# A change to a kernel

A Trainium2 kernel in raw Bass. Each change is traced through the code before it is run; then its result is given, and at the end why.

## The inputs

From the reference program:

~~~python
kernel_name = 'mk_decoder_preln_d2_seqx_r8_9a8519'
~~~

The reference program's inputs, by name, type and shape:

~~~text
x: float32 [16, 256, 128]
ctx_1024: float32 [16, 64, 128]
L0_attn_Wq: float32 [128, 1024]
L0_attn_Wk: float32 [128, 1024]
L0_attn_Wv: float32 [128, 1024]
L0_attn_Wo: float32 [1024, 128]
L0_attn_bo: float32 [128]
L0_xattn_W_lin: float32 [256, 128]
L0_xattn_b_lin: float32 [128]
L0_xattn_W_gate: float32 [256, 128]
L0_xattn_b_gate: float32 [128]
L0_ffn_ln_gamma: float32 [128]
L0_ffn_ln_beta: float32 [128]
L0_ffn_router_w: float32 [128, 8]
L0_ffn_gate_up_w: float32 [8, 128, 1024]
L0_ffn_down_w: float32 [8, 512, 128]
L0_ffn_shared_gate_up_w: float32 [128, 256]
L0_ffn_shared_down_w: float32 [128, 128]
L1_attn_qkv_w: float32 [384, 128]
L1_attn_qkv_b: float32 [384]
L1_attn_out_w: float32 [128, 128]
L1_attn_out_b: float32 [128]
L1_xattn_w_q: float32 [128, 128]
L1_xattn_w_kv: float32 [256, 128]
L1_xattn_w_out: float32 [128, 128]
L1_xattn_b_out: float32 [128]
L1_ffn_gate_w: float32 [128, 8]
L1_ffn_wg: float32 [8, 128, 64]
L1_ffn_wu: float32 [8, 128, 64]
L1_ffn_wd: float32 [8, 64, 128]
L1_ffn_sg: float32 [128, 128]
L1_ffn_su: float32 [128, 128]
L1_ffn_sd: float32 [128, 128]
~~~

## The kernel

This version passes the check below. Parts that the changes do not touch are left out, as marked.

~~~python
from contextlib import ExitStack
import numpy as np
import concourse.bass as bass
from concourse import mybir
F32 = mybir.dt.float32
F32R = mybir.dt.float32r
BF16 = mybir.dt.bfloat16
I32 = mybir.dt.int32
ALU = mybir.AluOpType
ACT = mybir.ActivationFunctionType
AX = mybir.AxisListType
P = 128
B = 16
S = 256
D = 128
L = 64
H = 16
T = B * S
NT = T // P
BT = S // P
DH0 = 64
PAIRS = H // 2
E = 8
F0 = 512
CAUSAL = P + 2 * P
# ... lines 26 to 40 left out
    def sem(self, name):
        self.sems.append(self.nc.alloc_semaphore(f"{self.tag}_{name}"))
        return self.sems[-1]
# ... lines 44 to 46 left out
class LayerNorm:
    def __init__(self, ph, g, tag, keep_rows=False, source=None, scale=None, shift=None):
        self.g, self.keep_rows = g, keep_rows
        self.source, self.scale, self.shift = g.x if source is None else source, scale, shift
# ... lines 51 to 60 left out
        self.rows = ph.sb(f"{tag}_rows", [P, 2, BT, D])
# ... lines 62 to 74 left out
    def aggregate(self, dve, b, j=0):
        nc = self.nc
        for k in range(BT):
            nc.vector.bn_aggr(self.moments[:, j, k, :], self.partial[:, j, k, :]).then_inc(self.moments_done, 1)
# ... lines 79 to 86 left out
    def apply(self, dve, b, j=0, ahead=1):
        nc, g = self.nc, self.g
        dve.wait_ge(self.rstd_done, b + 1)
        if not (isinstance(b, int) and b < ahead):
            dve.wait_ge(self.turned, START + b - ahead + 1)
        out, done = (self.rows, self.rows_done) if self.scale is None else (self.plain, self.plain_done)
        kept = g.rows[:, bass.ds(b * BT, BT), :]
        for k in range(BT):
            args = (self.source[:, bass.ds(b * BT + k, 1), :], self.moments[:, j, k, 0:1], self.power[:, j, k:k + 1],
                    ALU.subtract, ALU.mult)
            nc.vector.tensor_scalar(out[:, j, k, :], *args).then_inc(done, 1)
            if self.keep_rows and self.scale is None:
                nc.vector.tensor_scalar(g.rows[:, bass.ds(b * BT + k, 1), :], *args)
        if self.scale is not None:
            dve.wait_ge(self.plain_done, b * BT + BT)
            nc.vector.tensor_tensor(self.scaled[:, j, :, :], self.plain[:, j, :, :], self.scale, ALU.mult).then_inc(self.scaled_done, 1)
            dve.wait_ge(self.scaled_done, b + 1)
            nc.vector.tensor_tensor(self.rows[:, j, :, :], self.scaled[:, j, :, :], self.shift, ALU.add).then_inc(self.rows_done, BT)
            if self.keep_rows:
                nc.vector.tensor_tensor(kept, self.scaled[:, j, :, :], self.shift, ALU.add)
    def turn(self, pe, b, out, j=0):
        pe.wait_ge(self.rows_done, b * BT + BT)
        for k in range(BT):
            mm = pe.transpose(out[:, k * P:(k + 1) * P], self.rows[:, j, k, :], self.g.ident[:])
        mm.then_inc(self.turned, 1)
# ... lines 112 to 115 left out
    def wait_kept(self, pe, count):
        pe.wait_ge(self.kept, START + count)
    def keep(self, act, b, turned):
        act.wait_ge(self.turned, START + b + 1)
        self.nc.scalar.copy(self.g.xnT[:, bass.ds(b * S, S)], turned).then_inc(self.kept, 1)
# ... lines 121 to 153 left out
def rounds(eng, new, count=B):
# ... lines 155 to 160 left out
        ph = Phase(nc, ctx, "prep")
# ... lines 162 to 174 left out
        ln = LayerNorm(ph, g, "ln")
# ... lines 176 to 235 left out
def layer0_attention(nc, g, d):
    with ExitStack() as ctx:
        ph = Phase(nc, ctx, "a0")
        psA = ph.ps("psA", [P, 2, S])
        psS = ph.ps("psS", [P, 4, 512])
        psT = ph.ps("psT", [P, 512])
        psO = ph.ps("psO", [P, 512])
        psM = ph.ps("psM", [P, 512])
        cur = ph.sb("cur", [P, S])
        a_sb = ph.sb("a", [P, 2, 2, S])
        prob = ph.sb("prob", [P, 8, CAUSAL])
        probT = ph.sb("probT", [P, 4, CAUSAL])
        low = ph.sb("low", [P, 4, 2])
# ... lines 249 to 253 left out
        cur_ready = ph.sem("cur_ready")
        a_done = ph.sem("a_done")
        a_kept = ph.sem("a_kept")
        s_done = ph.sem("s_done")
        low_done = ph.sem("low_done")
        exp_done = ph.sem("exp_done")
# ... lines 260 to 262 left out
        t_kept = ph.sem("t_kept")
        v_done = ph.sem("v_done")
        v_kept = ph.sem("v_kept")
        pv_done = ph.sem("pv_done")
        o_kept = ph.sem("o_kept")
        y_done = ph.sem("y_done")
        y_used = ph.sem("y_used")
        x_done = ph.sem("x_done")
        seen = ph.sem("seen")
        ln = LayerNorm(ph, g, "ln", keep_rows=True)
# ... lines 273 to 275 left out
        def _(pe):
# ... lines 277 to 315 left out
            def turn(b, p, k):
                pe.wait_ge(norm_done, b * 32 + 4 * p - 6 + 2 * k)
                pe.wait_ge(t_kept, b * H + 2 * p - 4 + k)
                q = (p - 2) % PAIRS
                for c in range(3):
                    mm = pe.transpose(psT[:, c * P:(c + 1) * P], prob[:, 2 * (q % 4) + k, c * P:(c + 1) * P], g.ident[:])
                mm.then_inc(t_done, 1)
# ... lines 323 to 371 left out
        def _(act):
# ... lines 373 to 378 left out
            def keep_t(b, p, k):
                q = (p - 2) % PAIRS
                if not (isinstance(b, int) and b == 0 and p < 4):
                    act.wait_ge(pv_done, b * PAIRS + p - 3)
                act.wait_ge(t_done, b * H + 2 * p - 3 + k)
                nc.scalar.copy(probT[:, 2 * (q % 2) + k, :], psT[:, 0:CAUSAL]).then_inc(t_kept, 1)
            def exps(b, p, has_unit):
                if has_unit(p, 4):
                    act.wait_ge(t_done, b * H + 2 * p - 6)
                for k in range(2):
                    u = 2 * (p % 2) + k
                    act.wait_ge(low_done, b * 32 + 4 * p + 2 * k + 2)
                    for i, lo, hi in blocks:
                        nc.scalar.activation(prob[:, 2 * (p % 4) + k, lo:hi], psS[:, u, lo:hi], ACT.Exp, bias=low[:, u, i:i + 1],
                                             scale=-1.0, accum_out=total[:, u, i:i + 1]).then_inc(exp_done, 1)
# ... lines 394 to 476 left out
def layer0_context(nc, g, d):
    UQ = 2 * S
    UB = UQ // P
    EPS = 1e-8
    SMOOTH = 9.0
    with ExitStack() as ctx:
        ph = Phase(nc, ctx, "c0")
# ... lines 484 to 512 left out
        cur_ready = ph.sem("cur_ready")
# ... lines 514 to 531 left out
        pool_seen = ph.sem("pool_seen")
        x_done = ph.sem("x_done")
        ln = LayerNorm(ph, g, "ln", keep_rows=True)
        block = ctx.enter_context(nc.Block())
        ROUNDS = B // 8
# ... lines 537 to 545 left out
        def _(pe):
            ln.start_turned(pe)
            pe.wait_ge(consts_set, 4)
            def slots(r, new, has_unit):
                for p in range(4):
                    n, now, last = r * 4 + p, p % 2, 1 - p % 2
# ... lines 552 to 588 left out
        def _(act):
            ln.start_kept(act)
            def slots(r, new, has_unit):
                for p in range(4):
                    n, now = r * 4 + p, p % 2
# ... lines 594 to 606 left out
                    if new:
# ... lines 608 to 610 left out
                        for j in range(2):
                            rows = slice(j * L, (j + 1) * L)
                            nc.scalar.activation(e_bd[rows, now, j * S:(j + 1) * S], leaky[rows, now, :], ACT.Exp,
                                                 scale=sharp[rows, 0:1]).then_inc(e_done, 1)
# ... lines 615 to 619 left out
        def _(pool):
# ... lines 621 to 625 left out
            def slots(r, new, has_unit):
                for p in range(4):
# ... lines 628 to 633 left out
                    if has_unit(p, 2):
                        rows = bass.ds((n - 2) * UB, UB)
# ... lines 636 to 645 left out
        def _(dve):
            dve.wait_ge(consts_set, 4)
            def slots(r, new, has_unit):
                for p in range(4):
                    n, now = r * 4 + p, p % 2
# ... lines 651 to 707 left out
            seen = ph.sem("seen")
            rounds(dve, slots, ROUNDS)
class Routing:
# ... lines 711 to 719 left out
        self.exp_done = ph.sem(f"{tag}_exp_done")
# ... lines 721 to 745 left out
    def exponent(self, act):
        act.wait_ge(self.gap_done, 1)
        self.nc.scalar.activation(self.e_gap[:], self.gap[:], ACT.Exp).then_inc(self.exp_done, 1)
def layer0_route(nc, g, d):
    with ExitStack() as ctx:
        ph = Phase(nc, ctx, "r0")
# ... lines 752 to 758 left out
        before = ph.sb("before", [P, NT, E])
# ... lines 760 to 775 left out
        ln = LayerNorm(ph, g, "ln", keep_rows=True, source=g.rows, scale=g.gamma[:], shift=g.beta[:])
# ... lines 777 to 779 left out
        def _(pe):
            ln.all_turns(pe, psN)
            ln.wait_kept(pe, B)
# ... lines 783 to 827 left out
class SharedExpert:
    def __init__(self, ph, g, tag, w_in, w_out, clip):
# ... lines 830 to 838 left out
        self.y_done, self.x_done = ph.sem(f"{tag}_y_done"), ph.sem(f"{tag}_x_done")
    def tensor(self, pe, n, p, new, lagging):
        g = self.g
        if new:
            pe.wait_ge(self.hid_done, n)
            pe.matmul(self.psG[:], self.w_in[:, 0:P], g.xnT[:, bass.ds(n * 512, 512)], start=True, stop=True)
            pe.matmul(self.psU[:], self.w_in[:, P:2 * P], g.xnT[:, bass.ds(n * 512, 512)], start=True, stop=True).then_inc(self.in_done, 1)
        if lagging:
            pe.wait_ge(self.hid_done, n)
            pe.wait_ge(self.x_done, n - 1)
            for k in range(4):
                mm = pe.matmul(self.psY[:, k, :], self.hid[:, 1 - p, k * P:(k + 1) * P], self.w_out, start=True, stop=True)
            mm.then_inc(self.y_done, 1)
# ... lines 852 to 856 left out
    def vector(self, dve, n, p, new, lagging):
# ... lines 858 to 864 left out
        if lagging:
            rows = bass.ds((n - 1) * 4, 4)
            dve.wait_ge(self.y_done, n)
            v.tensor_tensor(g.x[:, rows, :], g.x[:, rows, :], self.psY[:], ALU.add).then_inc(self.x_done, 1)
# ... lines 869 to 873 left out
def layer0_shared_and_dispatch(nc, g, d):
    with ExitStack() as ctx:
        ph = Phase(nc, ctx, "s0")
# ... lines 877 to 880 left out
        def _(pool):
            for k in range(2):
                for t in range(NT):
                    nc.gpsimd.indirect_dma_start(out=g.sorted_in, out_offset=bass.IndirectOffsetOnAxis(ap=g.slot[:, k, t:t + 1], axis=0),
                                                 in_=g.rows[:, t, :], in_offset=None).then_inc(sent, 16)
# ... lines 886 to 895 left out
def layer0_experts(nc, g, d):
    FC = F0 // P
    with ExitStack() as ctx:
        ph = Phase(nc, ctx, "e0")
# ... lines 900 to 904 left out
        rows = ph.sb("rows", [P, 4, D])
# ... lines 906 to 921 left out
        y_done = ph.sem("y_done")
# ... lines 923 to 929 left out
        def _(sp):
            for n in range(4):
                sp.dma_start(rows[:, n, :], src[:, n, :]).then_inc(rows_in[n], 16)
            with sp.Fori(0, N // 4 - 1) as r:
                for k in range(4):
                    n = r * 4 + k
                    sp.wait_ge(turned, n + 1)
                    sp.dma_start(rows[:, k, :], src[:, bass.ds(n + 4, 1), :]).then_inc(rows_in[k], 16)
        @block.gpsimd
        def _(pool):
            with pool.Fori(0, N // 2) as r:
                for k in range(2):
                    pool.wait_ge(y_kept, r * 2 + k + 1)
                    nc.gpsimd.dma_start(dst[:, bass.ds(r * 2 + k, 1), :], y_sb[:, k, :]).then_inc(y_out[k], 16)
# ... lines 944 to 951 left out
        def _(pe):
            def slot(n, p, new, lagging):
                if new:
                    pe.wait_ge(rows_in[p], (n - p) * 4 + 16)
                    pe.wait_ge(cols_kept, n)
                    pe.transpose(psX[:, 0:P], rows[:, p, :], g.ident[:]).then_inc(turned, 1)
# ... lines 958 to 970 left out
                if lagging:
# ... lines 972 to 977 left out
                    mm.then_inc(y_done, 1)
            each(pe, slot)
        @block.scalar
        def _(act):
            def slot(n, p, new, lagging):
                if new:
# ... lines 984 to 986 left out
                    nc.scalar.copy(cols[:, p % 2, :], psX[:, 0:P]).then_inc(cols_kept, 1)
                if lagging:
                    act.wait_ge(h_turned, n - 1)
                    act.wait_ge(y_done, n - 2)
                    nc.scalar.copy(hidT[:], psH[:]).then_inc(h_kept, 1)
# ... lines 992 to 996 left out
        def _(dve):
            def slot(n, p, new, lagging):
# ... lines 999 to 1006 left out
                if lagging:
                    dve.wait_ge(y_done, n - 1)
# ... lines 1009 to 1012 left out
def layer0_combine(nc, g, d):
    with ExitStack() as ctx:
        ph = Phase(nc, ctx, "m0")
# ... lines 1016 to 1020 left out
        seen = ph.sem("seen")
        ln = LayerNorm(ph, g, "ln")
        block = ctx.enter_context(nc.Block())
        @block.gpsimd
        def _(pool):
            for b in range(B + 1):
                for t in range(b * BT, min(b * BT + BT, NT)):
                    if t >= RB:
                        pool.wait_ge(added, 2 * (t - RB) + 2)
                    for k in range(2):
                        nc.gpsimd.indirect_dma_start(out=back[:, t % RB, k, :], out_offset=None, in_=g.sorted_out,
                                                     in_offset=bass.IndirectOffsetOnAxis(ap=g.slot[:, k, t:t + 1], axis=0)).then_inc(fetched[t % RB], 16)
# ... lines 1033 to 1057 left out
def layer1_attention(nc, g, d):
    G4 = H // 4
    DH1 = D // H
    SCALAR_TURNS = (6,)
    VW = 32
    SCALE = float(np.float32(DH1) ** np.float32(-0.5))
    with ExitStack() as ctx:
        ph = Phase(nc, ctx, "a1")
        psA = ph.ps("psA", [P, 512])
        psS = ph.ps("psS", [P, 4, 512])
        psT = ph.ps("psT", [P, 512])
        psO = ph.ps("psO", [P, 512])
        psM = ph.ps("psM", [P, 512])
        cur = ph.sb("cur", [P, S])
# ... lines 1072 to 1079 left out
        probT = ph.sb("probT", [P, 8, BT * S])
        low = ph.sb("low", [P, 2, 4])
        v_aug = ph.sb("v_aug", [P, BT, H, VW])
        oT = ph.sb("oT", [P, S])
        inv = ph.sb("inv", [P, BT, 4])
        o_rows = ph.sb("o_rows", [P, BT, D])
        o_cols = ph.sb("o_cols", [P, S])
        resid = ph.sb("resid", [P, BT, D])
        sem = {name: ph.sem(name) for name in (
            "sel_loaded", "sel_ready", "v_zero", "v_one", "cur_ready", "proj_done", "qk_ready", "hi_done", "lo_done",
            "spread_done", "k4_kept", "q4_kept", "s_done", "low_done", "exp_done", "t_done", "t0_kept", "t1_kept",
            "v_done", "v_kept", "pv_done", "o_kept", "ot_done", "inv_done", "o_norm", "oc_done", "oc_kept", "y_done",
            "y_used", "x_done")}
        (sel_loaded, sel_ready, v_zero, v_one, cur_ready, proj_done, qk_ready, hi_done, lo_done, spread_done, k4_kept,
         q4_kept, s_done, low_done, exp_done, t_done, t0_kept, t1_kept, v_done, v_kept, pv_done, o_kept, ot_done,
         inv_done, o_norm, oc_done, oc_kept, y_done, y_used, x_done) = sem.values()
        bq_scaled = ph.sb("bq_scaled", [P, 1])
        bq_ready = ph.sem("bq_ready")
        pool_seen = ph.sem("pool_seen")
        ln = LayerNorm(ph, g, "ln")
# ... lines 1100 to 1111 left out
        def _(pe):
            ln.start_turned(pe)
            def project(b):
                pe.wait_ge(cur_ready, b + 1)
# ... lines 1116 to 1124 left out
            def scores(b, p, k, has_unit):
# ... lines 1126 to 1128 left out
                if has_unit(p, 2):
                    pe.wait_ge(exp_done, b * 32 + 4 * p - 6 + 2 * k)
# ... lines 1131 to 1134 left out
                mm.then_inc(s_done, 1)
            def turn(b, p, k):
                pe.wait_ge(exp_done, b * 32 + 4 * p - 6 + 2 * k)
                if k == 0:
                    pe.wait_ge(t1_kept, b * PAIRS + p - 2)
                else:
                    pe.wait_ge(t0_kept, b * PAIRS + p - 1)
                u = 2 * ((p - 2) % 4) + k
                for j in range(BT):
                    for i in range(BT):
                        mm = pe.transpose(psT[:, j * S + i * P:j * S + (i + 1) * P], prob[:, u, i * S + j * P:i * S + (j + 1) * P], g.ident[:])
                mm.then_inc(t_done, 1)
            def values(b, p):
# ... lines 1148 to 1150 left out
                pe.wait_ge(v_kept, b + 1 if p >= 4 else b)
                pe.wait_ge(o_kept, gamma)
# ... lines 1153 to 1158 left out
            def values_to_rows(gamma):
                pe.wait_ge(o_kept, gamma + 1)
                for i in range(BT):
                    mm = pe.transpose(psM[:, i * P:(i + 1) * P], oT[:, i * P:(i + 1) * P], g.ident[:])
# ... lines 1163 to 1166 left out
            def slots(b, new, prep, has_unit):
                for p in range(PAIRS):
# ... lines 1169 to 1171 left out
                    if has_unit(p, 2):
                        turn(b, p, 0)
                    if new:
                        scores(b, p, 1, has_unit)
                    if p == 3 and old:
                        pe.wait_ge(o_norm, b * G4 - 1)
                        values_to_rows(b * G4 - 1)
                    if p == 7 and old:
                        if new:
                            pe.wait_ge(o_norm, b * G4 + 1)
                        else:
                            pe.wait_ge(y_used, b)
                        ln.turn(pe, b - 1, psM)
                    if new and p in (0, 2, 4):
                        pe.wait_ge(v_kept, b + 1) if p == 4 else pe.wait_ge(q4_kept, b * G4 + p // 2 + 1)
# ... lines 1187 to 1190 left out
                    if has_unit(p, 2):
                        turn(b, p, 1)
                    if p == 1 and old:
                        pe.wait_ge(o_norm, b * G4 - 2)
                        values_to_rows(b * G4 - 2)
                    if p == 4 and old:
                        pe.wait_ge(oc_kept, b)
                        for i in range(BT):
                            mm = pe.matmul(psM[:, i * P:(i + 1) * P], o_cols[:, i * P:(i + 1) * P], g.wo1[:], start=True, stop=True)
                        mm.then_inc(y_done, 1)
                    if p == 5 and new:
                        if old:
                            pe.wait_ge(y_used, b)
# ... lines 1204 to 1206 left out
                    if new and p == 3:
                        pe.wait_ge(q4_kept, b * G4 + 3)
                        for j in range(BT):
                            mm = pe.matmul(psA[:, j * P:(j + 1) * P], cur[:, j * P:(j + 1) * P], g.wqkv1[:, 2, :], start=True, stop=True)
                        mm.then_inc(v_done, 1)
                    if p == 3 and old:
                        pe.wait_ge(o_norm, b * G4)
                        for i in range(BT):
                            mm = pe.transpose(psM[:, i * P:(i + 1) * P], o_rows[:, i, :], g.ident[:])
                        mm.then_inc(oc_done, 1)
                    if p == 7 and new:
                        if old:
                            ln.wait_kept(pe, b)
                        else:
                            pe.wait_ge(o_norm, 1)
# ... lines 1222 to 1227 left out
        def _(act):
            ln.start_kept(act)
            def copy_cur(b):
                nc.scalar.copy(cur[:], g.xnT[:, bass.ds(b * S, S)]).then_inc(cur_ready, 1)
            def keep_qk(b):
                act.wait_ge(proj_done, b + 1)
                nc.scalar.activation(qk[:, 0, :], psA[:, 0:S], ACT.Identity, bias=bq_scaled[:], scale=-SCALE).then_inc(qk_ready, 1)
                nc.scalar.activation(qk[:, 1, :], psA[:, S:2 * S], ACT.Identity, bias=g.bqk1[:, 1:2]).then_inc(qk_ready, 1)
            def keep_q4(b, G):
                act.wait_ge(k4_kept, b * G4 + G + 1)
                nc.scalar.copy(q4[:, G % 2, :], psA[:, 0:S]).then_inc(q4_kept, 1)
            def keep_t(b, p, k):
                if not (isinstance(b, int) and b == 0 and p < 6):
                    act.wait_ge(pv_done, b * G4 + (p - 4) // 2)
                act.wait_ge(t_done, b * H + 2 * p - 3 + k)
                nc.scalar.copy(probT[:, (2 * (p - 2) + k) % 8, :], psT[:]).then_inc(t1_kept if k else t0_kept, 1)
            def exps(b, p, has_unit):
                if has_unit(p, 4):
                    act.wait_ge(t_done, b * H + 2 * p - 6)
                for k in range(2):
                    act.wait_ge(low_done, b * H + 2 * p + k + 1)
                    for i in range(BT):
                        u = 2 * (p % 2) + k
                        nc.scalar.activation(prob[:, 2 * (p % 4) + k, i * S:(i + 1) * S], psS[:, u, i * S:(i + 1) * S], ACT.Exp,
                                             bias=low[:, p % 2, BT * k + i:BT * k + i + 1], scale=-1.0).then_inc(exp_done, 1)
            def first():
                act.wait_ge(sel_loaded, 16)
                nc.scalar.copy(sel[:], sel_in[:]).then_inc(sel_ready, 1)
# ... lines 1256 to 1259 left out
            def slots(b, new, prep, has_unit):
                for p in range(PAIRS):
                    old = has_unit(p, 8)
                    if has_unit(p, 2):
                        keep_t(b, p, 0)
                    if prep and p == 5:
                        keep_qk(b + 1)
                    if p == 7 and old:
                        ln.keep(act, b - 1, psM[:, 0:S])
                    if p in SCALAR_TURNS and has_unit(p, 2):
                        keep_t(b, p, 1)
                    if new:
                        exps(b, p, has_unit)
                    if new and p in (0, 2, 4):
                        keep_q4(b, p // 2 + 1)
                    if p % 2 == 0 and has_unit(p, 4):
                        gamma = b * G4 + (p - 4) // 2
                        if not (isinstance(b, int) and b == 0 and p == 4):
                            act.wait_ge(ot_done, gamma)
                        act.wait_ge(pv_done, gamma + 1)
                        nc.scalar.copy(oT[:], psO[:, 0:S]).then_inc(o_kept, 1)
                    if prep and p == 4:
                        act.wait_ge(v_done, b + 1)
                        copy_cur(b + 1)
                    if p == 3 and old:
                        act.wait_ge(oc_done, b)
                        nc.scalar.copy(o_cols[:], psM[:, 0:S]).then_inc(oc_kept, 1)
# ... lines 1287 to 1290 left out
        def _(dve):
            v = nc.vector
            def split(b):
                dve.wait_ge(qk_ready, b * 2 + 2)
                v.tensor_copy(qk_hi[:], qk[:]).then_inc(hi_done, 1)
                dve.wait_ge(hi_done, b + 1)
                v.tensor_tensor(qk_lo[:], qk[:], qk_hi[:].bitcast(F32), ALU.subtract).then_inc(lo_done, 1)
            def keep_k4(b, G):
                dve.wait_ge(spread_done, b * G4 + G + 1)
                if not (isinstance(b, int) and b == 0 and G < 2):
                    dve.wait_ge(s_done, b * H + 4 * G - 4)
                v.tensor_tensor(k4[:, G % 2, :, :], psA[:, S:2 * S].unsqueeze(1).to_broadcast([P, 4, S]),
                                g.head_mask[:].unsqueeze(2).to_broadcast([P, 4, S]), ALU.mult).then_inc(k4_kept, 1)
            def lows(b, p, has_unit):
                if has_unit(p, 2):
                    dve.wait_ge(exp_done, b * 32 + 4 * p - 4)
                for k in range(2):
                    dve.wait_ge(s_done, b * H + 2 * p + k + 1)
                    v.tensor_reduce(low[:, p % 2, BT * k:BT * k + BT], psS[:, 2 * (p % 2) + k, :].rearrange("p (i j) -> p i j", i=BT),
                                    AX.X, ALU.min).then_inc(low_done, 1)
            def keep_t(b, p):
                dve.wait_ge(t_done, b * H + 2 * p - 2)
                if not (isinstance(b, int) and b == 0 and p < 6):
                    dve.wait_ge(pv_done, b * G4 + (p - 4) // 2)
                v.tensor_copy(probT[:, (2 * (p - 2) + 1) % 8, :], psT[:]).then_inc(t1_kept, 1)
            def divide(gamma, G):
                dve.wait_ge(ot_done, gamma + 1)
                rows = psM[:, 0:S].rearrange("p (i h c) -> p i h c", i=BT, c=VW)
                v.reciprocal(inv[:], rows[:, :, :, DH1]).then_inc(inv_done, 1)
                dve.wait_ge(inv_done, gamma + 1)
                for i in range(BT):
                    x = v.tensor_tensor(o_rows[:, i, 4 * G * DH1:4 * (G + 1) * DH1].rearrange("p (h c) -> p h c", h=4),
                                        rows[:, i, :, 0:DH1], inv[:, i, :].unsqueeze(2).to_broadcast([P, 4, DH1]), ALU.mult)
                x.then_inc(o_norm, 1)
            def first():
                v.memset(v_aug[:], 0.0).then_inc(v_zero, 1)
                dve.wait_ge(v_zero, 1)
                v.memset(v_aug[:, :, :, DH1:DH1 + 1], 1.0).then_inc(v_one, 1)
                dve.wait_ge(v_one, 1)
                v.tensor_scalar(bq_scaled[:], g.bqk1[:, 0:1], -SCALE, None, ALU.mult).then_inc(bq_ready, 1)
                split(0)
                keep_k4(0, 0)
            def slots(b, new, prep, has_unit):
                for p in range(PAIRS):
# ... lines 1335 to 1337 left out
                    if p == 5 and old:
                        dve.wait_ge(x_done, b)
                        dve.sem_inc(seen, 1)
                        ln.stats(dve, b - 1)
                        ln.stats_landed(dve, b - 1)
                        dve.sem_inc(seen, 1)
                        ln.aggregate(dve, b - 1)
# ... lines 1345 to 1348 left out
                    if prep and p == 6:
                        split(b + 1)
                    if p == 6 and old:
                        ln.apply(dve, b - 1)
                    if prep and p == 7:
                        keep_k4(b + 1, 0)
                    if has_unit(p, 2) and p not in SCALAR_TURNS:
                        keep_t(b, p)
                    if p == 0 and old:
                        divide(b * G4 - 3, 1)
                    if p == 1 and old:
                        divide(b * G4 - 2, 2)
                    if p == 4 and old:
                        dve.wait_ge(y_done, b)
                        v.tensor_tensor(resid[:], psM[:, 0:S].rearrange("p (t d) -> p t d", t=BT),
                                        g.x[:, bass.ds((b - 1) * BT, BT), :], ALU.add).then_inc(y_used, 1)
                    if p == 5 and new:
                        if old:
                            dve.wait_ge(oc_done, b)
                        divide(b * G4, 0)
                    if p == 3 and new:
                        dve.wait_ge(v_done, b + 1)
                        v.tensor_tensor(v_aug[:, :, :, 0:DH1], psA[:, 0:S].rearrange("p (j h c) -> p j h c", j=BT, h=H),
                                        g.bv1[:], ALU.add).then_inc(v_kept, 1)
            seen = ph.sem("seen")
            all_rounds(dve, first, slots)
        @block.gpsimd
        def _(pool):
            with pool.Fori(0, B) as b:
                pool.wait_ge(y_used, b + 1)
                pool.sem_inc(pool_seen, 1)
                nc.gpsimd.tensor_tensor(g.x[:, bass.ds(b * BT, BT), :], resid[:], g.bo1[:], ALU.add).then_inc(x_done, 1)
                ln.rstd(pool, b)
def layer1_context(nc, g, d):
    DH1 = D // H
    VW = 32
    SCALE = float(np.float32(DH1) ** np.float32(-0.5))
    with ExitStack() as ctx:
        ph = Phase(nc, ctx, "c1")
        psS = ph.ps("psS", [P, BT, H, L])
        psT = ph.ps("psT", [P, PAIRS, P])
        psO = ph.ps("psO", [P, 2, S])
        psM = ph.ps("psM", [P, 512])
        cur = ph.sb("cur", [P, 2, S])
        ctx2 = ph.sb("ctx2", [P, 2, 2, L])
        kT = ph.sb("kT", [P, B * L])
        q_sb = ph.sb("q", [P, 2, S])
        k_bd = ph.sb("k_bd", [P, 2, H, L])
        v_bd = ph.sb("v_bd", [P, 2, PAIRS, VW])
        low = ph.sb("low", [P, BT, H])
        above = ph.sb("above", [P, BT, H, L])
        prob = ph.sb("prob", [P, BT, H * L])
        probT = ph.sb("probT", [P, PAIRS, BT, P])
        oT = ph.sb("oT", [P, 2, S])
        inv = ph.sb("inv", [P, 2 * BT, 4, 2])
        o_rows = ph.sb("o_rows", [P, BT, D])
        o_cols = ph.sb("o_cols", [P, S])
        resid = ph.sb("resid", [P, BT, D])
        (k_done, kT_ready, v_zero, v_set, cur_ready, ctx_ready, q_done, v_done, q_kept, v_kept, k_bd_ready, s_done, low_done,
         above_done, exp_done, t_done, t_kept, pv_done, o_kept, ot_done, inv_done, o_norm, oc_done, oc_kept, y_done, y_used,
         x_done, seen, pool_seen) = (ph.sem(name) for name in (
            "k_done kT_ready v_zero v_set cur_ready ctx_ready q_done v_done q_kept v_kept k_bd_ready s_done low_done "
            "above_done exp_done t_done t_kept pv_done o_kept ot_done inv_done o_norm oc_done oc_kept y_done y_used "
# ... lines 1412 to 1418 stand in the diff
            pe.sem_inc(oc_done, START)
            for c in range(2):
# ... lines 1421 to 1467 stand in the diff
                        for i in range(BT):
# ... lines 1469 to 1491 stand in the diff
            ln.start_kept(act)
            act.wait_ge(k_done, 1)
            nc.scalar.copy(kT[:], psS[:, 0, :, :].rearrange("p h l -> p (h l)")).then_inc(kT_ready, 1)
            def exps(n, i):
                act.wait_ge(above_done, n * BT + i + 1)
                if not (isinstance(n, int) and n == 0):
                    act.wait_ge(t_done, n * BT - BT + i + 1)
                nc.scalar.activation(prob[:, i, :], above[:, i, :, :].rearrange("p h l -> p (h l)"), ACT.Exp, scale=-1.0).then_inc(exp_done, 1)
            def keep_t(n, i):
                act.wait_ge(t_done, n * BT - BT + i + 1)
                if not (isinstance(n, int) and n == 1):
# ... lines 1503 to 1548 stand in the diff
            rounds(pool, slots, ROUNDS)
        @block.vector
        def _(dve):
            v = nc.vector
            v.memset(v_bd[:], 0.0).then_inc(v_zero, 1)
            dve.wait_ge(v_zero, 1)
# ... lines 1555 to 1573 stand in the diff
                            dve.wait_ge(oc_done, START + n - 2)
                        for j in range(2 * BT):
                            q, i = j // BT, j % BT
                            x = v.tensor_tensor(o_rows[:, i, q * 64:(q + 1) * 64].rearrange("p (c h w) -> p c h w", c=4, h=2),
                                                rows[:, j, :, 0:2 * DH1].rearrange("p c (h w) -> p c h w", h=2),
                                                inv[:, j, :, :].unsqueeze(3).to_broadcast([P, 4, 2, DH1]), ALU.mult)
                        x.then_inc(o_norm, 1)
                    if new:
                        dve.wait_ge(v_done, n + 1)
                        dve.wait_ge(q_kept, n + 1)
                        if has_unit(p, 2):
# ... lines 1585 to 1620 stand in the diff
        ph = Phase(nc, ctx, "r1")
        psL = ph.ps("psL", [P, NT, E])
        parts = ph.sb("parts", [P, 2, NT, E])
        logits_done = ph.sem("logits_done")
        route = Routing(ph, g, "rt")
        shared = SharedExpert(ph, g, "sh", g.shared_in1, g.shared_out1[:], False)
        block = ctx.enter_context(nc.Block())
        @block.tensor
        def _(pe):
            for t in range(NT):
                mm = pe.matmul(psL[:, t, :], g.xnT[:, t * P:(t + 1) * P], g.router1[:], start=True, stop=True)
            mm.then_inc(logits_done, 1)
            rounds(pe, shared.slots(lambda *a: shared.tensor(pe, *a)), T // 1024)
        @block.scalar
        def _(act):
            route.exponent(act)
            rounds(act, shared.slots(lambda *a: shared.scalar(act, *a)), T // 1024)
        @block.vector
        def _(dve):
            v = nc.vector
            dve.wait_ge(logits_done, 1)
            route.choose(dve, psL[:], g.top, g.weight)
            for k in range(2):
                x = v.tensor_tensor(parts[:, k, :, :], g.top[:, k, :, :],
                                    g.weight[:, k, :].unsqueeze(2).to_broadcast([P, NT, E]), ALU.mult)
            route.then(dve, x)
            route.then(dve, v.tensor_tensor(g.share[:], parts[:, 0, :, :], parts[:, 1, :, :], ALU.add))
            rounds(dve, shared.slots(lambda *a: shared.vector(dve, *a)), T // 1024)
def layer1_experts(nc, g, d, out):
    FC = 4
    I1 = 512 // E
    with ExitStack() as ctx:
        ph = Phase(nc, ctx, "e1")
        psG = ph.ps("psG", [P, 2, 512])
        psU = ph.ps("psU", [P, 2, 512])
        psH = ph.ps("psH", [P, 512])
        psY = ph.ps("psY", [P, 512])
        cols = ph.sb("cols", [P, 2, P])
        act_sb = ph.sb("act", [P, 2, 512])
        wide = ph.sb("wide", [P, 2, 512])
        hid = ph.sb("hid", [P, 2, 512])
        hidT = ph.sb("hidT", [P, 512])
        (cols_ready, gate_in, in_done, silu_done, wide_done, hid_done, h_turned, h_kept, y_done, x_done, stored) = (
            ph.sem(name) for name in "cols_ready gate_in in_done silu_done wide_done hid_done h_turned h_kept y_done x_done stored".split())
        block = ctx.enter_context(nc.Block())
        def each(eng, slot):
            def body(r, new, has_unit):
                for p in range(4):
                    slot(r * 4 + p, p, new, has_unit(p, 2))
            rounds(eng, body, NT // 4)
        @block.tensor
        def _(pe):
            def slot(n, p, new, lagging):
                if lagging:
                    pe.wait_ge(hid_done, n - 1)
                    pe.wait_ge(h_kept, n - 2)
                    for c in range(FC):
                        mm = pe.transpose(psH[:, c * P:(c + 1) * P], hid[:, p % 2, c * P:(c + 1) * P], g.ident[:])
# ... lines 1679 to 1685 left out
                if lagging:
                    pe.wait_ge(h_kept, n - 1)
                    pe.wait_ge(x_done, n - 2)
                    for c in range(FC):
                        mm = pe.matmul(psY[:, 0:D], hidT[:, c * P:(c + 1) * P], g.down1[:, c, :], start=(c == 0), stop=(c == FC - 1))
                    mm.then_inc(y_done, 1)
            each(pe, slot)
        @block.scalar
        def _(act):
            def slot(n, p, new, lagging):
                if new:
                    if lagging:
                        act.wait_ge(in_done, n - 1)
                    nc.scalar.copy(cols[:, p % 2, :], g.xnT[:, bass.ds(n * P, P)]).then_inc(cols_ready, 1)
                if lagging:
                    act.wait_ge(h_turned, n - 1)
                    act.wait_ge(y_done, n - 2)
                    nc.scalar.copy(hidT[:], psH[:]).then_inc(h_kept, 1)
# ... lines 1704 to 1710 left out
        def _(dve):
            def slot(n, p, new, lagging):
# ... lines 1713 to 1718 left out
                if lagging:
                    dve.wait_ge(y_done, n - 1)
                    row = bass.ds(n - 2, 1)
                    nc.vector.tensor_tensor(g.x[:, row, :], g.x[:, row, :], psY[:, 0:D], ALU.add).then_inc(x_done, 1)
            each(dve, slot)
        @block.gpsimd
        def _(pool):
            def slot(n, p, new, lagging):
                if new:
# ... lines 1728 to 1730 left out
                    pool.sem_inc(seen, 1)
                    nc.gpsimd.tensor_tensor(hid[:, p % 2, :].rearrange("p (e i) -> p e i", e=E),
                                            wide[:, p % 2, :].rearrange("p (e i) -> p e i", e=E),
                                            g.share[:, bass.ds(n, 1), :].rearrange("p t e -> p (t e)").unsqueeze(2).to_broadcast([P, E, I1]),
                                            ALU.mult).then_inc(hid_done, 1)
            seen = ph.sem("seen")
            each(pool, slot)
        @block.sync
        def _(sp):
            dst = out.rearrange("(t p) d -> p t d", p=P)
            with sp.Fori(0, NT // 4) as r:
                sp.wait_ge(x_done, r * 4 + 4)
                sp.dma_start(dst[:, bass.ds(r * 4, 4), :], g.x[:, bass.ds(r * 4, 4), :]).then_inc(stored, 16)
# ... lines 1744 to 1746 left out
def decoder(nc, d, out, upto=99):
# ... lines 1748 to 1754 left out
    with ExitStack() as ctx:
        g.x = hold(ctx, "x", [P, NT, D], load=False)
        g.xnT = hold(ctx, "xnT", [P, T], load=False)
        g.ident = hold(ctx, "ident", [P, P], load=False)
        g.eps = hold(ctx, "eps", [P, BT], load=False)
        g.minus_half = hold(ctx, "minus_half", [P, BT], load=False)
        g.ctx = hold(ctx, "ctx", [P, B * L // P, D], load=False)
        g.ctxT = hold(ctx, "ctxT", [P, B * L], load=False)
# ... lines 1763 to 1773 left out
        g.wq2 = hold(ctx, "wq2", [P, D])
        g.wk2 = hold(ctx, "wk2", [P, D])
        g.wv2 = hold(ctx, "wv2", [P, D])
        g.wo2 = hold(ctx, "wo2", [P, D])
# ... lines 1778 to 1788 left out
        with ExitStack() as layer0:
            g.rows = hold(layer0, "rows", [P, NT, D], load=False)
# ... lines 1791 to 1831 left out
        ph = Phase(nc, ctx, "out")
# ... lines 1833 to 1917 left out
~~~

## The check

Each version is built for the chip and then run in the instruction-level simulator with its race detector on. The run must end, and the outputs must be finite and agree with the reference within bounds. A version can fail by a data race, a semaphore race, a deadlock, NaN or inf, wrong values, a read of memory that it has not written, or a refusal by the build. The simulator fills memory that was never written with NaN and refuses most reads of bytes that still belong to an earlier tile. The race detector takes semaphore waits and drains, with what follows from them, as order. Queue order serves between TensorE's matmuls and transposes, except in the row-tile case below; on another engine it does not order a compute instruction's write after an earlier compute instruction's read, whatever the distance. It also counts as data races, when nothing orders them, two engines on one PSUM bank and 32-partition quadrant, reads included; two matmuls from different row tiles of one tiling mode into one bank and quadrant; and two Pool instructions in which different Q7 cores both read or both write the same 16 partitions, the cores being counted from each operand's start partition. A wait on an engine's compute instruction covers its earlier compute instructions. Most reads of SBUF or PSUM bytes last written under another tensor's name are refused, padding included.

## Change 1, to the kernel above

~~~diff
--- before.py
+++ after.py
@@ -1412,7 +1412,7 @@
             "x_done seen pool_seen").split())
         ln = LayerNorm(ph, g, "ln")
         block = ctx.enter_context(nc.Block())
-        ROUNDS = B // 2
+        ROUNDS = B // 4
         @block.tensor
         def _(pe):
             ln.start_turned(pe)
@@ -1421,47 +1421,47 @@
                 mm = pe.matmul(psS[:, 0, c * 8:(c + 1) * 8, :], g.wk2[:], g.ctxT[:, c * 512:(c + 1) * 512], start=True, stop=True)
             mm.then_inc(k_done, 1)
             pe.wait_ge(kT_ready, 1)
-            def turn_probs(n, i, p):
+            def turn_probs(n, i):
                 pe.wait_ge(exp_done, n * BT - BT + i + 1)
-                if i == 1:
-                    pe.wait_ge(t_kept, n * BT - 1)
+                if not (isinstance(n, int) and n == 1 and i == 0):
+                    pe.wait_ge(t_kept, n * BT - BT + i)
                 for q in range(PAIRS):
                     mm = pe.transpose(psT[:, q, :], prob[:, i, q * P:(q + 1) * P], g.ident[:])
                 mm.then_inc(t_done, 1)
             def slots(r, new, has_unit):
-                for p in range(2):
-                    n = r * 2 + p
+                for p in range(4):
+                    n, now, last = r * 4 + p, p % 2, 1 - p % 2
+                    if has_unit(p, 1):
+                        turn_probs(n, 0)
                     if has_unit(p, 2):
                         pe.wait_ge(o_kept, n - 1)
                         for j in range(2 * BT):
-                            mm = pe.transpose(psT[:, j, :], oT[:, j // BT, (j % BT) * P:(j % BT + 1) * P], g.ident[:])
+                            mm = pe.transpose(psO[:, j // BT, (j % BT) * P:(j % BT + 1) * P], oT[:, j // BT, (j % BT) * P:(j % BT + 1) * P], g.ident[:])
                         mm.then_inc(ot_done, 1)
                     if new:
                         pe.wait_ge(cur_ready, n + 1)
                         pe.wait_ge(ctx_ready, n + 1)
-                        if has_unit(p, 3):
-                            ln.wait_kept(pe, n - 2)
-                        pe.matmul(psM[:, 0:S], g.wq2[:], cur[:, p, :], start=True, stop=True).then_inc(q_done, 1)
-                        pe.matmul(psM[:, S:S + D], ctx2[:, p, :, :], g.wv2[:], start=True, stop=True).then_inc(v_done, 1)
+                        if has_unit(p, 4):
+                            ln.wait_kept(pe, n - 3)
+                        elif has_unit(p, 3):
+                            pe.wait_ge(y_used, 1)
+                        elif p:
+                            pe.wait_ge(v_kept, p)
+                            pe.wait_ge(q_kept, p)
+                        pe.matmul(psM[:, 0:S], g.wq2[:], cur[:, now, :], start=True, stop=True).then_inc(q_done, 1)
+                        pe.matmul(psM[:, S:S + D], ctx2[:, now, :, :], g.wv2[:], start=True, stop=True).then_inc(v_done, 1)
+                    if has_unit(p, 1):
+                        turn_probs(n, 1)
                     if has_unit(p, 2):
                         pe.wait_ge(o_norm, n - 1)
                         if new:
                             pe.wait_ge(v_kept, n + 1)
                             pe.wait_ge(q_kept, n + 1)
                         else:
-                            ln.wait_kept(pe, n - 2)
+                            ln.wait_kept(pe, n - 3)
                         for i in range(BT):
                             mm = pe.transpose(psM[:, i * P:(i + 1) * P], o_rows[:, i, :], g.ident[:])
                         mm.then_inc(oc_done, 1)
-                    if has_unit(p, 1):
-                        if has_unit(p, 2):
-                            pe.wait_ge(o_norm, n - 1)
-                        turn_probs(n, 0, p)
-                    if has_unit(p, 2):
-                        pe.wait_ge(oc_kept, n - 1)
-                        for i in range(BT):
-                            mm = pe.matmul(psM[:, i * P:(i + 1) * P], o_cols[:, i * P:(i + 1) * P], g.wo2[:], start=True, stop=True)
-                        mm.then_inc(y_done, 1)
                     if new:
                         pe.wait_ge(q_kept, n + 1)
                         pe.wait_ge(k_bd_ready, n + 1)
@@ -1469,23 +1469,28 @@
                             if has_unit(p, 1):
                                 pe.wait_ge(above_done, n * BT - BT + i + 1)
                             for c in range(2):
-                                mm = pe.matmul(psS[:, i, c * 8:(c + 1) * 8, :], q_sb[:, p, i * P:(i + 1) * P], k_bd[:, p, c * 8:(c + 1) * 8, :],
+                                mm = pe.matmul(psS[:, i, c * 8:(c + 1) * 8, :], q_sb[:, now, i * P:(i + 1) * P], k_bd[:, now, c * 8:(c + 1) * 8, :],
                                                start=True, stop=True)
                             mm.then_inc(s_done, 1)
+                    if has_unit(p, 2):
+                        pe.wait_ge(oc_kept, n - 1)
+                        for i in range(BT):
+                            mm = pe.matmul(psM[:, i * P:(i + 1) * P], o_cols[:, i * P:(i + 1) * P], g.wo2[:], start=True, stop=True)
+                        mm.then_inc(y_done, 1)
                     if has_unit(p, 1):
-                        turn_probs(n, 1, p)
                         pe.wait_ge(t_kept, n * BT)
                         pe.wait_ge(v_kept, n)
                         if has_unit(p, 2):
-                            pe.wait_ge(o_kept, n - 1)
+                            pe.wait_ge(o_norm, n - 1)
                         for q in range(2):
                             for c in range(4):
-                                mm = pe.matmul(psO[c * VW:(c + 1) * VW, q, :], v_bd[:, 1 - p, 4 * q + c, :], probT[:, 4 * q + c, :, :],
+                                mm = pe.matmul(psO[c * VW:(c + 1) * VW, q, :], v_bd[:, last, 4 * q + c, :], probT[:, 4 * q + c, :, :],
                                                start=True, stop=True)
                         mm.then_inc(pv_done, 1)
-                    if has_unit(p, 2):
-                        pe.wait_ge(y_used, n - 1)
-                        ln.turn(pe, n - 2, psM)
+                    if has_unit(p, 3):
+                        if has_unit(p, 2):
+                            pe.wait_ge(y_used, n - 1)
+                        ln.turn(pe, n - 3, psM)
             rounds(pe, slots, ROUNDS)
         @block.scalar
         def _(act):
@@ -1503,46 +1508,47 @@
                     act.wait_ge(pv_done, n - 1)
                 nc.scalar.copy(probT[:, :, i, :], psT[:]).then_inc(t_kept, 1)
             def slots(r, new, has_unit):
-                for p in range(2):
-                    n = r * 2 + p
+                for p in range(4):
+                    n, now = r * 4 + p, p % 2
                     if new:
                         if has_unit(p, 2):
                             act.wait_ge(q_done, n - 1)
-                        nc.scalar.copy(cur[:, p, :], g.xnT[:, bass.ds(n * S, S)]).then_inc(cur_ready, 1)
+                        nc.scalar.copy(cur[:, now, :], g.xnT[:, bass.ds(n * S, S)]).then_inc(cur_ready, 1)
+                    if has_unit(p, 1):
+                        keep_t(n, 0)
+                    if new:
                         act.wait_ge(v_done, n + 1)
                         if has_unit(p, 2):
                             act.wait_ge(s_done, n * BT - BT)
-                        nc.scalar.activation(q_sb[:, p, :], psM[:, 0:S], ACT.Copy, scale=-SCALE).then_inc(q_kept, 1)
+                        nc.scalar.activation(q_sb[:, now, :], psM[:, 0:S], ACT.Copy, scale=-SCALE).then_inc(q_kept, 1)
+                    if has_unit(p, 1):
+                        keep_t(n, 1)
                     if has_unit(p, 2):
                         act.wait_ge(oc_done, START + n - 1)
                         nc.scalar.copy(o_cols[:], psM[:, 0:S]).then_inc(oc_kept, 1)
-                    if has_unit(p, 1):
-                        keep_t(n, 0)
                     if new:
                         exps(n, 0)
-                    if has_unit(p, 1):
-                        keep_t(n, 1)
-                    if new:
-                        exps(n, 1)
                     if has_unit(p, 1):
                         act.wait_ge(pv_done, n)
                         if has_unit(p, 2):
                             act.wait_ge(ot_done, n - 1)
                         nc.scalar.copy(oT[:], psO[:]).then_inc(o_kept, 1)
-                    if has_unit(p, 2):
-                        ln.keep(act, n - 2, psM[:, 0:S])
+                    if has_unit(p, 3):
+                        ln.keep(act, n - 3, psM[:, 0:S])
+                    if new:
+                        exps(n, 1)
             rounds(act, slots, ROUNDS)
         @block.gpsimd
         def _(pool):
             pool.wait_ge(kT_ready, 1)
             def slots(r, new, has_unit):
-                for p in range(2):
-                    n = r * 2 + p
+                for p in range(4):
+                    n, now = r * 4 + p, p % 2
                     if new:
                         if has_unit(p, 2):
                             pool.wait_ge(s_done, n * BT - BT)
                             pool.sem_inc(pool_seen, 1)
-                        nc.gpsimd.tensor_tensor(k_bd[:, p, :, :], kT[:, bass.ds(n * L, L)].unsqueeze(1).to_broadcast([P, H, L]),
+                        nc.gpsimd.tensor_tensor(k_bd[:, now, :, :], kT[:, bass.ds(n * L, L)].unsqueeze(1).to_broadcast([P, H, L]),
                                                 g.head_mask16[:].unsqueeze(2).to_broadcast([P, H, L]), ALU.mult).then_inc(k_bd_ready, 1)
                     if has_unit(p, 2):
                         ln.rstd(pool, n - 2)
@@ -1555,19 +1561,27 @@
             v.memset(v_bd[0:L, :, :, 2 * DH1:2 * DH1 + 1], 1.0).then_inc(v_set, 1)
             v.memset(v_bd[L:P, :, :, 2 * DH1 + 1:2 * DH1 + 2], 1.0).then_inc(v_set, 1)
             dve.wait_ge(v_set, 2)
+            def scores_less_minimum(n, i, has_last):
+                dve.wait_ge(s_done, n * BT + i + 1)
+                if i == 0 and has_last:
+                    dve.wait_ge(exp_done, n * BT)
+                v.tensor_reduce(low[:, i, :], psS[:, i, :, :], AX.X, ALU.min).then_inc(low_done, 1)
+                dve.wait_ge(low_done, n * BT + i + 1)
+                v.tensor_tensor(above[:, i, :, :], psS[:, i, :, :], low[:, i, :].unsqueeze(2).to_broadcast([P, H, L]),
+                                ALU.subtract).then_inc(above_done, 1)
             def slots(r, new, has_unit):
-                for p in range(2):
-                    n = r * 2 + p
+                for p in range(4):
+                    n, now = r * 4 + p, p % 2
                     if new:
                         if has_unit(p, 2):
                             dve.wait_ge(v_done, n - 1)
                             dve.sem_inc(seen, 1)
                         for j in range(2):
-                            i = v.tensor_copy(ctx2[:, p, j, :], g.ctxT[:, bass.ds(n * L, L)])
+                            i = v.tensor_copy(ctx2[:, now, j, :], g.ctxT[:, bass.ds(n * L, L)])
                         i.then_inc(ctx_ready, 1)
                     if has_unit(p, 2):
                         dve.wait_ge(ot_done, n - 1)
-                        rows = psT[:, 0:2 * BT, :].rearrange("p j (c w) -> p j c w", w=VW)
+                        rows = psO[:].rearrange("p q (i c w) -> p (q i) c w", i=BT, w=VW)
                         v.reciprocal(inv[:], rows[:, :, :, 2 * DH1:2 * DH1 + 2]).then_inc(inv_done, 1)
                         dve.wait_ge(inv_done, n - 1)
                         if has_unit(p, 3):
@@ -1585,36 +1599,28 @@
                             dve.wait_ge(pv_done, n - 1)
                         for k in range(2):
                             half = slice(k * L, (k + 1) * L)
-                            x = v.tensor_copy(v_bd[half, p, :, k * DH1:(k + 1) * DH1],
+                            x = v.tensor_copy(v_bd[half, now, :, k * DH1:(k + 1) * DH1],
                                               psM[half, S:S + D].rearrange("p (q h w) -> p q h w", h=2, w=DH1)[:, :, k, :])
                         x.then_inc(v_kept, 1)
+                    if has_unit(p, 3):
+                        ln.apply(dve, n - 3)
+                    if new:
+                        scores_less_minimum(n, 0, has_unit(p, 1))
                     if has_unit(p, 2):
                         dve.wait_ge(y_done, n - 1)
                         rows = bass.ds((n - 2) * BT, BT)
                         v.tensor_tensor(resid[:], psM[:, 0:S].rearrange("p (t d) -> p t d", t=BT), g.x[:, rows, :], ALU.add).then_inc(y_used, 1)
+                    if new:
+                        scores_less_minimum(n, 1, False)
+                    if has_unit(p, 2):
                         dve.wait_ge(y_used, n - 1)
                         v.tensor_tensor(g.x[:, rows, :], resid[:], g.bo2[:], ALU.add).then_inc(x_done, 1)
                         dve.wait_ge(x_done, n - 1)
                         dve.sem_inc(seen, 1)
                         ln.stats(dve, n - 2)
                         ln.stats_landed(dve, n - 2)
-                        if not new:
-                            dve.sem_inc(seen, 1)
-                    if new:
-                        for i in range(BT):
-                            dve.wait_ge(s_done, n * BT + i + 1)
-                            if i == 0 and has_unit(p, 1):
-                                dve.wait_ge(exp_done, n * BT)
-                            v.tensor_reduce(low[:, i, :], psS[:, i, :, :], AX.X, ALU.min).then_inc(low_done, 1)
-                            dve.wait_ge(low_done, n * BT + i + 1)
-                            v.tensor_tensor(above[:, i, :, :], psS[:, i, :, :], low[:, i, :].unsqueeze(2).to_broadcast([P, H, L]),
-                                            ALU.subtract).then_inc(above_done, 1)
-                            if i == 0 and has_unit(p, 2):
-                                ln.aggregate(dve, n - 2)
-                    elif has_unit(p, 2):
+                        dve.sem_inc(seen, 1)
                         ln.aggregate(dve, n - 2)
-                    if has_unit(p, 2):
-                        ln.apply(dve, n - 2)
             rounds(dve, slots, ROUNDS)
 def layer1_route_and_shared(nc, g, d):
     with ExitStack() as ctx:
~~~

### Trace

1. Hunks in diff order, all in `layer1_context`.
- `ROUNDS = B // 4`: four slots per round, n = 4r + p.
- PE `turn_probs`: psT (2 banks), `t_kept`, `exp_done`; the wait now applies to both i.
- PE `slots`: parity `now`/`last` for cur, ctx2, q_sb, k_bd, v_bd; oT is turned into psO instead of psT; new psM guards (`wait_kept n-3`, `y_used 1`, `v_kept p`); oc and y matmuls moved; pv waits `o_norm`; `ln.turn` lags three units instead of two.
- ACT: order of `keep_t`, q_sb, o_cols, `exps`, oT; `ln.keep` of n - 3.
- Pool: parity only.
- DVE: `scores_less_minimum` split out, rows read from psO, `ln.apply(n - 3)` moved ahead of the scores, `aggregate` at slot end.

2. Rounds. The body of `rounds` is left out. The calls fit a first trip with unit p present when p >= k, full middle trips, and a tail with `new` false and p < k. The changed code relies on that: inside `if has_unit(p, 3):` the inner `if has_unit(p, 2):` can differ only in a tail at p = 2, since p >= 3 implies p >= 2. With B = 16, the tail is n = 16, 17, 18 with lag-3 units 13, 14, 15. Every unit 0..15 is thus normalised.

3. psT. Does a turn overwrite probabilities not yet copied? At n = 1, i = 0, nothing is there. At n = 1, i = 1 the wait is `t_kept` 1. At n = 6, i = 0 it is 10, which is units 0..4 both halves; i = 1 waits 11. ACT `keep_t(n, 0)` waits `t_done` 2n - 1, which the first turn of the slot gives. Closed.

4. psO. PE writes pv(n-1); ACT copies it to oT (`pv_done` n, then `o_kept` n). Next slot PE waits `o_kept` n - 1 in its own numbering and turns oT into psO. DVE waits `ot_done` n - 1, reads, then raises `o_norm`. The next pv waits `o_norm` n - 1. At n = 2: o_kept 1, ot_done 1, o_norm 1, pv_done 2. One writer and one reader at a time hold the bank. The view `"p q (i c w) -> p (q i) c w"` merges q stride 256 with i stride 128, legally, to [P, 4, 4, 32], which matches inv [P, 4, 4, 2]. Closed.

5. psM within the main rounds.
- n = 1 waits v_kept 1, q_kept 1; n = 2 waits 2 of each.
- n = 3 waits `y_used` 1: slot 2's last psM use is the y of unit 0, and the q and v reads of slot 2 were awaited before `o_rows` was turned.
- n = 4 waits kept START + 1: slot 3 ended with `ln.turn(0)`, kept by ACT as the first.
- Within slot n: DVE copies v after `q_kept`, PE turns o_rows after `v_kept` and `q_kept`, writes y after `oc_kept`, and writes the turn of n - 3 after `y_used` n - 1.
Each overwrite follows its reader. Closed for slots 0..15.

6. psM in the tail.
- n = 16: `ln.wait_kept(pe, n - 3)` asks START + 13, which covers unit 12, turned in slot 15. Then oc, y of unit 14, `y_used` 15, `ln.turn(13)`.
- n = 17: kept START + 14 covers unit 13. Then oc, y of unit 15, `y_used` 16, `ln.turn(14)` into psM. ACT then does `ln.keep(act, 14, psM[:, 0:S])`.
- n = 18: has_unit(2, 1) and has_unit(2, 2) are false and `new` is false. PE reaches `ln.turn(pe, 15, psM)` with neither `wait_kept` nor `y_used`.
Does anything order the ACT read of psM for unit 14 before this write?

7. The only PE wait is in `turn`: `pe.wait_ge(self.rows_done, b * BT + BT)`, i.e. 32. That comes from DVE `ln.apply(dve, 15)`, which waits `rstd_done` 16 and `turned` START + 15. The second says that turn(14) has finished writing, not that ACT has read it. `rstd_done` 16 comes from Pool in slot 17, after moments of unit 15; DVE got there by `y_done` 16 and its own x, stats and aggregate steps. `y_done` 16 precedes turn(14) on PE, so no path runs through keep(14). DVE's slot 18 has no score or y step either, so no ACT semaphore enters. `keep` itself waits only `turned` START + 15.
So once turn(14) lands, ACT's copy of psM and DVE's two `tensor_scalar` followed by PE's transposes run independently. PE may write psM[:, 0:256] while ACT reads the same bytes. Trainium's PSUM notes say that a TensorE write and a ScalarE read of one bank and quadrant at once raise a collision. This stays open as an unordered read and write.

8. Deadlock. Middle slot n: PE's first turn needs exps(n-1, 0). The second needs exps(n-1, 1), which ends ACT's slot n - 1 after `ln.keep(n-4)`, fed by PE's slot n - 1. DVE's apply(n-3) needs rstd(n-3), from Pool's slot n - 1. exps(n, 0) needs DVE scores 0, after PE scores. pv does not need exps(n, 1). DVE scores 1 needs only y matmul and `s_done`. No cycle appears.

9. Layernorm buffers. apply(n-3) reads moments in slot n; aggregate(n-2) writes them later in the same slot. DVE queue order is not enough, but `dve.wait_ge(y_used, n - 1)` is a wait on a later DVE instruction and covers the apply. Pool's rstd(n-2) writes power after aggregate, hence after apply(n-3). Rows are reused after `turned` START + n - 3. Closed.

10. Other parities. v_bd[now] is rewritten after pv_done n - 1, whose user was unit n - 2. q_sb waits s_done 2n - 2, k_bd likewise, cur waits q_done n - 1 and ctx2 v_done n - 1. above is rewritten after `exp_done` 2n. Closed.

11. Weighing. Only the final slot fails: the unconditional turn of unit 15 into psM lacks an edge from ACT's keep of unit 14. The missing order exists on every schedule, so the race detector should report it whatever the timing. No build refusal or hang is seen before it. The forecast is a data race on psM in the tail slot n = 18.

Verdict before the run: it fails with a data race (chance of passing: 8 in 100).

### Result

The version failed with a data race.

~~~text
PsumBankConflict: PSUM bank conflict (core 0): PE WRITE(c1_psM) and the earlier Activation READ(c1_psM) both use PSUM bank 7, partitions 0-31, and nothing orders them: the earlier instruction is Activation instruction #2279 and engine PE is only synchronized with Activation instructions through #2278.
Prior Instruction I-8130 : ACT TensorCopy wait:S[c1_ln_turned]>=16 out=[dt.float32@xnT_set+3584:[[4096, 128], [1, 256]]] in=[dt.float32@c1_psM_set:[[512, 128], [1, 256]]]  update:S[c1_ln_kept]++1
Current Instruction I-7838 :  PE Matmult wait:S[c1_ln_rows_done]>=32 out=[dt.float32@c1_psM_set:[[512, 128], [1, 128]]] in=[dt.float32@ident_set:[[128, 128], [1, 128]], dt.float32@c1_ln_rows_set:[[512, 128], [1, 128]]] start_tensor_calc=True stop_tensor_calc=True is_transpose=True tile_size=(128, 128) tile_position=(0, 0) 
~~~

## Trying a fix

Steps 6 and 7 found this. Activation #2279, waiting `c1_ln_turned` 16, is `keep` of unit 14; PE, synchronized through #2278, writes `c1_psM` as `ln.turn(pe, 15, psM)`, waiting `c1_ln_rows_done` 32. The repair must supply `kept` START + 15 in the lag-3 tail slot lacking `y_used`.

~~~diff
--- before.py
+++ after.py
@@ -1491,4 +1491,6 @@
                         if has_unit(p, 2):
                             pe.wait_ge(y_used, n - 1)
+                        else:
+                            ln.wait_kept(pe, n - 3)
                         ln.turn(pe, n - 3, psM)
             rounds(pe, slots, ROUNDS)
~~~

At n = 18 the new branch waits for START + 15, which the copy of unit 14 supplies. That copy needs only `turned` START + 15, raised by PE in slot 17, so the wait closes no cycle. Slots 3 to 17 keep the `y_used` branch. Only the last turn and `keep` of unit 15 follow here, and they look ordered. The remaining risk is a fault in later phases, or a left-out part of `rounds` that differs from the reading. Chance of passing: 92 in 100.

The patched version passed the check.

The run confirms the repair in the simulator only; the patched version was not run on a chip. The patch cures the fault and keeps the whole change. It gives up the overlap of the turn of unit 15 with the copy of unit 14.

## Why change 1 failed

The rule comes from the check and the PSUM page: two engines on one bank and quadrant need an order, and a TensorE write during a ScalarE read raises an error and can corrupt the read. Before the change each `ln.turn` shared its condition with the `y_used` wait and with the `o_rows` turn, itself behind an ACT read or `wait_kept`. A chip is exposed too: without the wait, only timing keeps them apart.

The trace in hindsight. Steps 6 and 7 decided it, and they hold. Step 2 infers the tail from the calls, since the body of `rounds` is left out; the message bears it out. Step 9's order of rstd after aggregate rests on left-out lines of `LayerNorm`. The patched version differs from the traced one only in the added wait, and its run shows no race, hang or wrong value left in the places closed by steps 3 to 5 and 8 to 10, in the simulator only.

To carry over. When a software pipeline gains a lag stage, run each drain slot by hand: a buffer guard nested under an earlier lag's condition vanishes in the last slot, so check that the final overwrite is still ordered, by a wait, an explicit drain or what follows from them, after the previous reader and not merely after the previous writer.
